# A change to a kernel

A Trainium2 kernel in raw Bass. Each change is traced through the code before it is run; then its result is given, and at the end why.

## The inputs

From the reference program:

~~~python
kernel_name = 'mk_cond_seq_d2_seqx_r2_f8a922'
~~~

The reference program's inputs, by name, type and shape:

~~~text
x: float32 [2, 2048, 512]
cond_256: float32 [2, 128]
L0_cond_norm_w: float32 [512, 128]
L0_cond_up_w: float32 [4096, 512]
L0_cond_down_w: float32 [512, 2048]
L1_cond_Wd: float32 [128, 512]
L1_cond_bd: float32 [128]
L1_cond_Wu: float32 [512, 128]
L1_cond_bu: float32 [512]
L1_cond_Wdd: float32 [65536, 128]
L1_cond_bdd: float32 [65536]
L1_cond_Wdu: float32 [65536, 128]
L1_cond_bdu: float32 [65536]
~~~

## The kernel

This version passes the check below. Parts that the changes do not touch are left out, as marked.

~~~python
from contextlib import ExitStack
import numpy as np
import concourse.bass as bass
from concourse import mybir
from concourse.alu_op_type import AluOpType as ALU
F32 = mybir.dt.float32
F16 = mybir.dt.float16
F8 = mybir.dt.float8e4
I32 = mybir.dt.int32
ACT = mybir.ActivationFunctionType
AX_X = mybir.AxisListType.X
AR = bass.bass_isa.ReduceOp
P = 128
B, S, D = 2, 2048, 512
FF = 2048
H = 128
BN = 128
TB = 512
WIDTHS = [TB] * (B * S // TB - 1) + [TB // 2] * 2
NB = len(WIDTHS)
FIRST = [sum(WIDTHS[:i]) for i in range(NB)]
BATCH = [t // S for t in FIRST]
LT = TB // 2
KD = D // P
NP = FF // P
UW = 2 * P
QG = 4
EPS_RMS = 1e-6
EPS_QUANT = 1e-5
DELTA_SCALE = 0.1
ROUND = 1.5 * 2.0 ** 23
EXP_MASK = 0x7F800000
RSQRT_SEED = 0x5F3759DF
NEWTON = 3
U_EXP, X_EXP = 14, 9
NG_HALF = BN * D // (4 * 512)
NG = 2 * NG_HALF
STEPS = NB * NP
DW_FIRST, DW_LAST = 4, 48
ASSEMBLE = DW_LAST + 1
def groups_of_step(p):
    n = DW_LAST - DW_FIRST + 1
    if not DW_FIRST <= p <= DW_LAST:
        return range(0)
    at = p - DW_FIRST
    return range(at * NG // n, (at + 1) * NG // n)
def adapter_step(i):
    return {0: 52, 1: 58}.get(i, (i + 2) * NP + 2)
def mid_free(n):
    return adapter_step(n) // NP - 1
STAT_PAIR = 10
def aux_plan():
    uses = [("stat", 0), ("scale", 0), ("rs", 0)]
    for p in range(STEPS):
        i, j = divmod(p, NP)
        uses += [("dw", g) for g in groups_of_step(p)]
        if j == STAT_PAIR and i + 1 < NB:
            uses.append(("stat", i + 1))
        for n in range(NB):
            if p == adapter_step(n):
                uses.append(("mid", n))
            if p == adapter_step(n) + 1:
                uses += [("up", n, k) for k in range(KD)]
        if j == NP - 2 and i + 1 < NB:
            uses.append(("rs", i + 1))
        if j == NP - 1:
            if i > 0:
                uses += [("y", i - 1, k) for k in range(KD)]
    uses += [("mid", NB - 2)] + [("up", NB - 2, k) for k in range(KD)]
    uses += [("y", NB - 1, k) for k in range(KD)]
    uses += [("mid", NB - 1)] + [("up", NB - 1, k) for k in range(KD)]
    return {key: n for n, key in enumerate(uses)}
def build(nc, x, cond, norm_w, up_w, down_w, Wd, bd, Wu, bu, Wdd, bdd, Wdu, bdu, out):
    aux = aux_plan()
    aux_keys = list(aux)
    with ExitStack() as ctx:
        def sb(name, shape, dt=F32):
            return ctx.enter_context(nc.sbuf_tensor(name, shape, dt))
        def sem(name):
            return ctx.enter_context(nc.semaphore(name))
# ... lines 81 to 83 left out
        x_sb = sb("x_sb", [P, 4, KD, TB])
# ... lines 85 to 92 left out
        stage = sb("stage", [P, 2, TB])
        l1_wd = sb("l1_wd", [P, B, KD, BN])
        l1_wu = sb("l1_wu", [P, B, D])
        mid = sb("mid", [P, TB])
        hmax = sb("hmax", [P, TB])
        hstep = sb("hstep", [P, TB])
        qscale = sb("qscale", [P, TB])
# ... lines 100 to 102 left out
        bd_sb = sb("bd_sb", [P, 1])
# ... lines 104 to 118 left out
        wmean = sb("wmean", [P, 1])
# ... lines 120 to 122 left out
        rs = sb("rs", [P, 2, KD])
# ... lines 124 to 128 left out
        up_ps = [ctx.enter_context(nc.psum_tensor(f"up_ps{n}", [P, TB], F32)) for n in range(4)]
        aux_ps = [ctx.enter_context(nc.psum_tensor(f"aux_ps{n}", [P, TB], F32)) for n in range(4)]
        def bank(*key):
            return aux_ps[aux[key] % 4]
# ... lines 133 to 136 left out
        s_x = [sem(f"s_load_x{n}") for n in range(4)]
        s_x0 = [sem(f"s_load_first{k}") for k in range(KD)]
        s_move = [sem(f"s_move{n}") for n in range(2)]
        s_store = [sem(f"s_store{n}") for n in range(4)]
        s_zero = sem("s_zero")
        s_const = sem("s_const")
        s_gate = sem("s_gate")
        s_val = sem("s_val")
        s_aux = sem("s_aux")
        s_um = sem("s_um")
        s_uma = sem("s_uma")
        s_umul = sem("s_umul")
        s_uhi = sem("s_uhi")
# ... lines 150 to 165 left out
        s_ma = sem("s_ma")
        s_qm = sem("s_qm")
        s_q = sem("s_q")
        s_x1 = sem("s_x1")
        s_relu = sem("s_relu")
        s_out = sem("s_out")
        s_dabs = sem("s_dabs")
# ... lines 173 to 177 left out
        s_chain = sem("s_chain")
        def aux_ready(eng, *key):
            eng.wait_ge(s_aux, aux[key] + 1)
        def reader_done(key):
            kind, i = key[:2]
            return {
                "scale": (s_cs, 1),
                "stat": (s_ms, i + 1),
                "rs": (s_xs, KD * (i + 1)),
                "dw": (s_stage, i + 1),
                "y": (s_x1, KD * i + key[-1] + 1),
                "mid": (s_relu, i + 1),
                "up": (s_out, KD * i + key[-1] + 1),
            }[kind]
        block = ctx.enter_context(nc.Block())
        def pieces(i, dram, k=None):
            ks = slice(0, KD) if k is None else slice(k, k + 1)
            return [(x_sb[:, i % 4, ks, t:t + LT], dram[(FIRST[i] + t) // LT][:, ks, :])
                    for t in range(0, WIDTHS[i], LT)]
        def moved(i, first=0):
            return 16 * sum(WIDTHS[n] // LT for n in range(first, i + 1) if n % 4 == i % 4)
        @block.sync
        def _(sp):
            def load_u(j):
                if j >= 4:
                    sp.wait_ge(s_ulo, j - 3)
                sp.dma_start(u_raw[:, j % 4, :, :], up_w[j]).then_inc(s_u[j % 4], 16)
            def load_d(n):
                if 2 <= n < 10:
                    sp.wait_ge(s_dabs, n - 1)
                elif n >= 10:
                    sp.wait_ge(s_wq, n - 9)
                sp.dma_start(d_raw[:, n % 2, :], down_w[n % 8]).then_inc(s_d[n % 2], 16)
            def load_w(n):
                if n >= 4:
                    sp.wait_ge(s_aux, aux["dw", (n - 4) // 2] + 1)
                src = Wdd if n < NG else Wdu
                sp.dma_start(w_ring[:, n % 4, :], src[n % NG]).then_inc(s_w[n % 4], 16)
            def load_x(i):
                if i >= 4:
                    sp.wait_ge(s_store[i % 4], moved(i - 4))
                if i == 3:
                    sp.wait_ge(s_wq, 8)
                if i == 0:
                    for k in range(KD):
                        for dst, src in pieces(i, x, k):
                            sp.dma_start(dst, src).then_inc(s_x0[k], 16)
                    return
                for dst, src in pieces(i, x):
                    sp.dma_start(dst, src).then_inc(s_x[i % 4], 16)
            def store(i):
                sp.wait_ge(s_out, KD * (i + 1))
                for src, dst in pieces(i, out):
                    sp.dma_start(dst, src).then_inc(s_store[i % 4], 16)
            load_x(0)
            load_u(0)
            sp.dma_start(norm_raw, norm_w).then_inc(s_small, 16)
            sp.wait_ge(s_zero, 1)
            sp.dma_start(cond_sb[:, 0:B], cond).then_inc(s_small, 16)
            sp.dma_start(bd_sb[:, :], bd).then_inc(s_small, 16)
            sp.dma_start(bu_sb[:, :], bu).then_inc(s_small, 16)
            load_u(1)
            load_u(2)
            for g in groups_of_step(DW_FIRST):
                load_w(2 * g)
                load_w(2 * g + 1)
            for p in range(STEPS):
# ... lines 245 to 255 left out
                if p == DW_LAST:
                    for n, parts in ((2 * NG, (Wd, bdd)), (2 * NG + 1, (Wu, bdu))):
                        sp.wait_ge(s_aux, aux["dw", (n - 4) // 2] + 1)
                        for c, part in enumerate(parts):
                            sp.dma_start(w_ring[:, n % 4, 512 * c:512 * c + 512], part)\
                                .then_inc(s_w[n % 4], 16)
                for n in range(NB):
                    if p == adapter_step(n) + 3:
                        store(n)
                        if n == 0:
                            load_x(4)
                if j == 4 and i + 1 < NB and i + 1 != 4:
                    load_x(i + 1)
            for i in (NB - 2, NB - 1):
                store(i)
            for n in range(4):
                sp.wait_ge(s_store[n], moved(max(range(n, NB, 4))))
        @block.gpsimd
        def _(pool):
            pool.memset(ones[:, :], 1.0).then_inc(s_const, 1)
# ... lines 276 to 293 left out
            pool.wait_ge(s_dsum, 1)
            pool.partition_all_reduce(dsum_all[:, :], dsum[:, :], P, AR.add).then_inc(s_dsuma, 1)
            for i in range(1, NB):
                all_h(i)
        @block.scalar
        def _(act):
            def squares(i):
                w = WIDTHS[i]
                if i:
                    act.wait_ge(s_x[i % 4], moved(i, 1))
                for k in range(KD):
                    if i == 0:
                        act.wait_ge(s_x0[k], moved(0))
                    n = (KD - 1) * i + k - 1
                    if k == 0:
                        if i:
                            act.wait_ge(s_gm, 2 * (i - 1) + 1)
                        dst = work[:, 0:w]
                    else:
                        if k <= 2 and i:
                            act.wait_ge(s_xlo, KD * i)
                        if k > 2:
                            act.wait_ge(s_sqr, n - 1)
                        dst = tmp[:, k % 2, 0:w]
                    act.activation(dst, x_sb[:, i % 4, k, 0:w], ACT.Square).then_inc(s_sq, 1)
            def x_high(i):
                w = WIDTHS[i]
                for k in range(KD):
                    act.wait_ge(s_xs, KD * i + k + 1)
                    act.activation(x_hi[:, k, 0:w], tmp[:, k % 2, 0:w], ACT.Copy)\
                        .then_inc(s_xhi, 1)
            def u_high(j):
                act.wait_ge(s_umul, 3 * j + 1)
                act.activation(u_hi[:, j, :, :], u_raw[:, j % 4, :, :], ACT.Copy,
                               scale=um_mul[:, j:j + 1]).then_inc(s_uhi, 1)
# ... lines 329 to 332 left out
            def stage_group(g):
# ... lines 334 to 339 left out
                for b in range(B):
# ... lines 341 to 343 left out
                    else:
                        dst = l1_wu[g - NG_HALF:g - NG_HALF + 97:32, b, :]
                    act.dma_start(dst, rows).then_inc(s_move[g % 2], 16)
            def adapter_relu(n):
                aux_ready(act, "mid", n)
                if n:
                    aux_ready(act, "up", n - 1, KD - 1)
                w = WIDTHS[n]
                act.wait_ge(s_x1, KD * mid_free(n))
                act.activation(mid[:, 0:w], bank("mid", n)[:, 0:w], ACT.Relu, bias=bd_sb[:, 0:1])\
                    .then_inc(s_relu, 1)
            act.wait_ge(s_const, 1)
            act.activation(ms_half[:, 0:1], ones[:, :], ACT.Gelu).then_inc(s_table, 1)
            squares(0)
            u_high(0)
            x_high(0)
            u_high(1)
            for p in range(STEPS):
                i, j = divmod(p, NP)
                act.wait_ge(s_gate, p + 1)
                if i == 0:
                    act.wait_ge(s_umul, 3 * (j + 1))
                if p >= 2:
                    act.wait_ge(s_h, p - 1)
                w = WIDTHS[i]
                act.activation(gelu[:, p % 2, 0:w], up_ps[2 * (p % 2)][:, 0:w], ACT.Gelu,
# ... lines 370 to 374 left out
                if j > 0:
                    for g in groups_of_step(p - 1):
                        stage_group(g)
                if j == STAT_PAIR - 2 and i + 1 < NB:
                    squares(i + 1)
                for n in range(NB):
                    if p == adapter_step(n) + 1:
                        adapter_relu(n)
                if j == NP - 1 and i + 1 < NB:
                    x_high(i + 1)
                if j == NP - 1:
                    for g in groups_of_step(p):
                        stage_group(g)
            adapter_relu(NB - 2)
            adapter_relu(NB - 1)
        @block.tensor
        def _(pe):
            def take(*key):
                n = aux[key]
                if n >= 4:
                    pe.wait_ge(*reader_done(aux_keys[n - 4]))
                return aux_ps[n % 4]
# ... lines 397 to 421 left out
            def adapter_group(g):
                ps = take("dw", g)
                for q in range(4):
                    n = 2 * g + q // 2
                    if q % 2 == 0:
                        pe.wait_ge(s_w[n % 4], 16 * (n // 4 + 1))
                    mm = pe.matmul(ps[32 * q:32 * q + 32, :], cond_sb[:, :],
                                   w_ring[:, n % 4, 512 * (q % 2):512 * (q % 2) + 512],
                                   start=True, stop=True)
                mm.then_inc(s_aux, 1)
            def stat(i):
                ps = take("stat", i)
                pe.wait_ge(s_sqr, (KD - 1) * (i + 1))
                for t in range(WIDTHS[i] // P):
                    mm = pe.matmul(ps[:, t:t + 1], work[:, P * t:P * t + P], ones[:, :],
                                   start=True, stop=True)
                mm.then_inc(s_aux, 1)
            def spread_rs(i):
                ps = take("rs", i)
                pe.wait_ge(s_rs, i + 1)
                for t in range(WIDTHS[i] // P):
                    mm = pe.transpose(ps[:, P * t:P * t + P],
                                      rs[:, i % 2, t:t + 1].to_broadcast([P, P]), ident[:, :])
                mm.then_inc(s_aux, 1)
            def down(i, k):
# ... lines 447 to 451 left out
                for c in range(NP):
                    mm = pe.matmul(ps[:, 0:w], wq[:, c, P * k:P * k + P], q_sb[:, c, 0:w],
                                   start=(c == 0), stop=(c == NP - 1))
                mm.then_inc(s_aux, 1)
            def last_down(i):
                w = WIDTHS[i]
                banks = [take("y", i, k) for k in range(KD)]
                for c in range(NP):
                    pe.wait_ge(s_q, NP * i + c + 1)
                    for k in range(KD):
                        mm = pe.matmul(banks[k][:, 0:w], wq[:, c, P * k:P * k + P],
                                       q_sb[:, c, 0:w],
                                       start=(c == 0), stop=(c == NP - 1))
                        if c == NP - 1:
                            mm.then_inc(s_aux, 1)
            def adapter_mid(i):
                ps = take("mid", i)
                w = WIDTHS[i]
                pe.wait_ge(s_l1w, 4)
                for k in range(KD):
                    pe.wait_ge(s_x1, KD * i + k + 1)
                    mm = pe.matmul(ps[:, 0:w], l1_wd[:, BATCH[i], k, :], x_sb[:, i % 4, k, 0:w],
                                   start=(k == 0), stop=(k == KD - 1))
                mm.then_inc(s_aux, 1)
            def adapter_up(i):
                pe.wait_ge(s_relu, i + 1)
                for k in range(KD):
                    ps = take("up", i, k)
                    w = WIDTHS[i]
                    pe.matmul(ps[:, 0:w], l1_wu[:, BATCH[i], P * k:P * k + P], mid[:, 0:w],
                              start=True, stop=True).then_inc(s_aux, 1)
            pe.wait_ge(s_const, 3)
            stat(0)
            pe.wait_ge(s_small, 64)
            ps = take("scale", 0)
            for k in range(KD):
                mm = pe.matmul(ps[:, B * k:B * k + B], norm_raw[:, P * k:P * k + P],
                               cond_sb[:, 0:B], start=True, stop=True)
            mm.then_inc(s_aux, 1)
            spread_rs(0)
            for p in range(STEPS):
                i, j = divmod(p, NP)
                pair(p)
                for g in groups_of_step(p):
                    adapter_group(g)
                if j == STAT_PAIR and i + 1 < NB:
                    stat(i + 1)
                for n in range(NB):
                    if p == adapter_step(n):
                        adapter_mid(n)
                    if p == adapter_step(n) + 1:
                        adapter_up(n)
                if j == NP - 2 and i + 1 < NB:
                    spread_rs(i + 1)
                if j == NP - 1:
                    if i > 0:
                        for k in range(KD):
                            down(i - 1, k)
            adapter_mid(NB - 2)
            adapter_up(NB - 2)
            last_down(NB - 1)
            adapter_mid(NB - 1)
            adapter_up(NB - 1)
        @block.vector
        def _(dve):
            links = [0]
            def link(ins):
                ins.then_inc(s_chain, 1)
                links[0] += 1
                dve.wait_ge(s_chain, links[0])
# ... lines 522 to 528 left out
            def u_max(j):
                dve.wait_ge(s_u[j % 4], 16 * (j // 4 + 1))
                dve.tensor_reduce(um[:, j:j + 1],
                                  u_raw[:, j % 4, :, :].rearrange("p k m -> p (k m)"), AX_X,
                                  ALU.max, apply_absolute_value=True).then_inc(s_um, 1)
            def u_scale(j):
                dve.wait_ge(s_uma, j + 1)
                power_of_two(um_pow[:, j:j + 1], um_mul[:, j:j + 1], um_all[:, j:j + 1], U_EXP,
                             lambda ins: ins.then_inc(s_umul, 1))
                for b in range(B):
                    dve.tensor_scalar(unscale[:, b, j:j + 1], um_pow[:, j:j + 1],
                                      2.0 ** -(U_EXP + X_EXP), cs_pow[:, b:b + 1],
                                      ALU.mult, ALU.mult).then_inc(s_umul, 1)
            def u_low(j):
                dve.wait_ge(s_uhi, j + 1)
                dve.wait_ge(s_umul, 3 * j + 1)
                flat = lambda t: t.rearrange("p k m -> p (k m)")
                dve.scalar_tensor_tensor(out=flat(u_lo[:, j, :, :]),
                                         in0=flat(u_raw[:, j % 4, :, :]),
                                         scalar=um_mul[:, j:j + 1], in1=flat(u_hi[:, j, :, :]),
                                         op0=ALU.mult, op1=ALU.subtract).then_inc(s_ulo, 1)
            def condition():
                aux_ready(dve, "scale", 0)
                ins = dve.tensor_scalar(cs[:, :, :].rearrange("p k b -> p (k b)"),
                                        bank("scale", 0)[:, 0:KD * B], 1.0, None, ALU.add)
                ins.then_inc(s_cs, 1)
                dve.wait_ge(s_cs, 1)
                dve.tensor_reduce(cs_max[:, :], cs[:, :, :].rearrange("p k b -> p b k"), AX_X,
                                  ALU.max, apply_absolute_value=True).then_inc(s_cm, 1)
# ... lines 558 to 560 left out
                for b in range(B):
                    link(dve.tensor_scalar(cs_x[:, :, b], cs[:, :, b], cs_mul[:, b:b + 1], None,
                                           ALU.mult))
            def add_squares(i):
                for k in range(1, KD):
                    dve.wait_ge(s_sq, KD * i + k + 1)
                    n = (KD - 1) * i + k
                    if k > 1:
                        dve.wait_ge(s_sqr, n - 1)
                    w = WIDTHS[i]
                    dve.tensor_tensor(work[:, 0:w], work[:, 0:w], tmp[:, k % 2, 0:w], ALU.add)\
                        .then_inc(s_sqr, 1)
# ... lines 573 to 575 left out
                ins = dve.tensor_scalar(ms[:, 0:w], bank("stat", i)[:, 0:w], 1.0 / D, EPS_RMS,
                                        ALU.mult, ALU.add)
# ... lines 578 to 592 left out
                    if n < NEWTON - 1:
                        link(ins)
                ins.then_inc(s_rs, 1)
            def prepare(i, aside=None):
                w = WIDTHS[i]
                aux_ready(dve, "rs", i)
                dve.wait_ge(s_sqr, (KD - 1) * (i + 1))
                if i:
                    dve.wait_ge(s_val, NP * i)
                def low(k):
                    dve.wait_ge(s_xhi, KD * i + k + 1)
                    dve.wait_ge(s_xs, KD * i + k + 1)
                    dve.tensor_tensor(x_lo[:, k, 0:w], tmp[:, k % 2, 0:w], x_hi[:, k, 0:w],
                                      ALU.subtract).then_inc(s_xlo, 1)
                for k in range(KD):
# ... lines 608 to 611 left out
                        scalar=cs_x[:, k, BATCH[i]:BATCH[i] + 1], in1=x_sb[:, i % 4, k, 0:w],
                        op0=ALU.mult, op1=ALU.mult)
                    ins.then_inc(s_xs, 1)
                    if k == 0 and aside:
                        aside()
                    if k >= 1:
                        low(k - 1)
                low(KD - 1)
            def multiply(p):
                i, j = divmod(p, NP)
                dve.wait_ge(s_val, p + 1)
                dve.wait_ge(s_gelu, p + 1)
                if i == 0:
                    dve.wait_ge(s_umul, 3 * (j + 1))
                else:
                    dve.wait_ge(s_q, p + 1 - NP)
                w = WIDTHS[i]
                dve.scalar_tensor_tensor(out=h_sb[:, j, 0:w], in0=up_ps[2 * (p % 2) + 1][:, 0:w],
                                         scalar=unscale[:, BATCH[i], j:j + 1],
                                         in1=gelu[:, p % 2, 0:w], op0=ALU.mult, op1=ALU.mult)\
                    .then_inc(s_h, 1)
# ... lines 633 to 652 left out
            def scales(i):
                w = WIDTHS[i]
                dve.wait_ge(s_ma, i + 1)
                link(dve.tensor_scalar(hstep[:, 0:w], work[:, 0:w], EPS_QUANT, 1.0 / 127.0,
                                       ALU.max, ALU.mult))
                link(dve.reciprocal(qscale[:, 0:w], hstep[:, 0:w]))
            def y_scale(i):
                w = WIDTHS[i]
                if i >= 2:
                    aux_ready(dve, "up", i - 1, KD - 1)
                link(dve.tensor_scalar(mid[:, 0:w], hstep[:, 0:w], wmean[:, 0:1], None, ALU.mult))
            def q_product(i, c):
                w = WIDTHS[i]
                h = h_sb[:, c, 0:w]
                dve.tensor_tensor(h, h, qscale[:, 0:w], ALU.mult).then_inc(s_qm, 1)
            def q_round(i, c):
                w = WIDTHS[i]
                if c == 0 and i:
                    aux_ready(dve, "y", i - 1, KD - 1)
                dve.wait_ge(s_qm, NP * i + c + 1)
                dve.tensor_scalar(q_sb[:, c, 0:w], h_sb[:, c, 0:w], ROUND, -ROUND, ALU.add,
                                  ALU.add).then_inc(s_q, 1)
            def residual(i, k):
                aux_ready(dve, "y", i, k)
                w = WIDTHS[i]
                y, xk = bank("y", i, k)[:, 0:w], x_sb[:, i % 4, k, 0:w]
                link(dve.tensor_tensor(y, y, mid[:, 0:w], ALU.mult))
                dve.tensor_tensor(xk, y, xk, ALU.add).then_inc(s_x1, 1)
            def finish(i, k):
                aux_ready(dve, "up", i, k)
                w = WIDTHS[i]
                xk = x_sb[:, i % 4, k, 0:w]
                dve.scalar_tensor_tensor(out=xk, in0=bank("up", i, k)[:, 0:w],
                                         scalar=bu_sb[:, k:k + 1], in1=xk,
                                         op0=ALU.add, op1=ALU.add).then_inc(s_out, 1)
            def down_mean():
                dve.wait_ge(s_dabs, 8)
# ... lines 690 to 702 left out
            def assemble():
                for n in range(2):
                    dve.wait_ge(s_move[n], 16 * B * NG // 2)
                for n, dst in ((0, l1_wd[:, :, :, :].rearrange("p b k n -> p b (k n)")),
# ... lines 707 to 709 left out
                    for b in range(B):
                        link(dve.tensor_tensor(dst[:, b, :], dst[:, b, :],
                                               w_ring[:, slot, 512:1024], ALU.add))
                        dve.scalar_tensor_tensor(out=dst[:, b, :], in0=dst[:, b, :],
                                                 scalar=DELTA_SCALE, in1=w_ring[:, slot, 0:512],
                                                 op0=ALU.mult, op1=ALU.add).then_inc(s_l1w, 1)
            dve.memset(cond_sb[:, :], 0.0).then_inc(s_zero, 1)
            add_squares(0)
            u_max(0)
            condition()
            rsqrt(0)
            condition_scale()
            u_scale(0)
            u_max(1)
            prepare(0, lambda: u_low(0))
            u_scale(1)
            for p in range(STEPS):
                i, j = divmod(p, NP)
# ... lines 728 to 737 left out
                multiply(p)
                if i == 0 and j + 2 < NP:
                    u_scale(j + 2)
                if j == STAT_PAIR - 2 and i + 1 < NB:
                    add_squares(i + 1)
                if j == STAT_PAIR + 1 and i + 1 < NB:
                    rsqrt(i + 1)
                if j % QG == QG - 1 and j < NP - 1:
                    group_max(i, j // QG)
                if i == 1 and j < 8:
                    down_quantise(j)
                if p == ASSEMBLE:
                    assemble()
                for n in range(NB):
                    if p == adapter_step(n) + 2:
                        for k in range(KD):
                            finish(n, k)
                if j == NP - 1:
                    if i + 1 < NB:
                        prepare(i + 1)
                    group_max(i, j // QG)
                    if i == 0:
                        down_mean()
                    if i > 0:
                        y_scale(i - 1)
                        residual(i - 1, 0)
                    scales(i)
                    if i == 0:
                        down_scale()
                    else:
                        for k in range(1, KD):
                            residual(i - 1, k)
            i = NB - 1
            q_product(i, 0)
            for c in range(NP):
                if c + 1 < NP:
                    q_product(i, c + 1)
                q_round(i, c)
                if 4 <= c < 4 + KD:
                    finish(i - 1, c - 4)
            y_scale(i)
            for k in range(KD):
                residual(i, k)
            for k in range(KD):
                finish(i, k)
def kernel(x, cond_256, L0_cond_norm_w, L0_cond_up_w, L0_cond_down_w, L1_cond_Wd, L1_cond_bd,
           L1_cond_Wu, L1_cond_bu, L1_cond_Wdd, L1_cond_bdd, L1_cond_Wdu, L1_cond_bdu):
    import concourse.bacc as bacc
    from concourse.bass_utils import run_bass_kernel_spmd
    lay = {
        "x": np.asarray(x).reshape(B * S // LT, LT, KD, P).transpose(0, 3, 2, 1),
        "cond": np.asarray(cond_256).T,
        "norm_w": np.asarray(L0_cond_norm_w).T,
        "up_w": np.asarray(L0_cond_up_w).reshape(2, NP, P, KD, P).transpose(1, 4, 3, 0, 2)
# ... lines 792 to 806 left out
    arrays, args = {}, []
    for name, a in lay.items():
        a = np.ascontiguousarray(a)
        arrays[f"in_{name}"] = a
        args.append(nc.dram_tensor(f"in_{name}", a.shape, mybir.dt.from_np(a.dtype),
                                   kind="ExternalInput").ap())
    args.append(nc.dram_tensor("out", (B * S // LT, P, KD, LT), F32, kind="ExternalOutput").ap())
    build(nc, *args)
    got = run_bass_kernel_spmd(nc, [arrays], core_ids=[0]).results[0]["out"]
    return np.ascontiguousarray(got.transpose(0, 3, 2, 1)).reshape(B, S, D)
~~~

## The check

Each version is built for the chip and then run in the instruction-level simulator with its race detector on. The run must end, and the outputs must be finite and agree with the reference within bounds. A version can fail by a data race, a semaphore race, a deadlock, NaN or inf, wrong values, a read of memory that it has not written, or a refusal by the build. The simulator fills memory that was never written with NaN and refuses most reads of bytes that still belong to an earlier tile.

## Change 1, to the kernel above

~~~diff
--- before.py
+++ after.py
@@ -20,7 +20,6 @@
 NB = len(WIDTHS)
 FIRST = [sum(WIDTHS[:i]) for i in range(NB)]
 BATCH = [t // S for t in FIRST]
-LT = TB // 2
 KD = D // P
 NP = FF // P
 UW = 2 * P
@@ -36,39 +35,49 @@
 NG_HALF = BN * D // (4 * 512)
 NG = 2 * NG_HALF
 STEPS = NB * NP
-DW_FIRST, DW_LAST = 4, 48
+EARLY = 2
+DW_FIRST, DW_LAST = 4, 84
 ASSEMBLE = DW_LAST + 1
 def groups_of_step(p):
-    n = DW_LAST - DW_FIRST + 1
     if not DW_FIRST <= p <= DW_LAST:
         return range(0)
-    at = p - DW_FIRST
-    return range(at * NG // n, (at + 1) * NG // n)
-def adapter_step(i):
-    return {0: 52, 1: 58}.get(i, (i + 2) * NP + 2)
-def mid_free(n):
-    return adapter_step(n) // NP - 1
-STAT_PAIR = 10
+    def before(q):
+        q -= q % NP == NP - 1
+        return EARLY + max(q - DW_FIRST, 0) * (NG - EARLY) // (DW_LAST + 1 - DW_FIRST)
+    return range(before(p), before(p + 1))
+PARKED = (0, 1, 2)
+ADAPTER_STEP = {3: ASSEMBLE + 2, 0: ASSEMBLE + 9, 4: 6 * NP + 2, 5: 7 * NP + 2, 6: 8 * NP + 2}
+BACK_STEP = {0: ASSEMBLE + 6, 2: 7 * NP + 6, 1: 8 * NP + 6}
+TAIL = (2, 7, 1, 8)
+ADAPTERS = list(ADAPTER_STEP) + list(TAIL)
+TENANTS = [[("x", 0), ("x", 4), ("x", 8)],
+           [("x", 1), ("x", 5), ("back", 2)],
+           [("x", 2), ("x", 6), ("back", 1)],
+           [("x", 3), ("back", 0), ("x", 7)]]
+FIRST_IN = [1, 0, 0, 0]
+def seat(kind, i):
+    return next((slot, t.index((kind, i))) for slot, t in enumerate(TENANTS) if (kind, i) in t)
+SQUARES = 8
+GROUP_MAX = (3, 7, 13)
+STAT_PAIR = 12
 def aux_plan():
-    uses = [("stat", 0), ("scale", 0), ("rs", 0)]
+    def adapter(n):
+        return [("mid", n)] + [("up", n, k) for k in range(KD)]
+    uses = [("scale", 0), ("stat", 0), ("rs", 0)] + [("dw", g) for g in range(EARLY)]
     for p in range(STEPS):
         i, j = divmod(p, NP)
         uses += [("dw", g) for g in groups_of_step(p)]
         if j == STAT_PAIR and i + 1 < NB:
             uses.append(("stat", i + 1))
-        for n in range(NB):
-            if p == adapter_step(n):
-                uses.append(("mid", n))
-            if p == adapter_step(n) + 1:
-                uses += [("up", n, k) for k in range(KD)]
+        for n, step in ADAPTER_STEP.items():
+            if p == step:
+                uses += adapter(n)
         if j == NP - 2 and i + 1 < NB:
             uses.append(("rs", i + 1))
-        if j == NP - 1:
-            if i > 0:
-                uses += [("y", i - 1, k) for k in range(KD)]
-    uses += [("mid", NB - 2)] + [("up", NB - 2, k) for k in range(KD)]
-    uses += [("y", NB - 1, k) for k in range(KD)]
-    uses += [("mid", NB - 1)] + [("up", NB - 1, k) for k in range(KD)]
+        if j == NP - 1 and i > 0:
+            uses += [("y", i - 1, k) for k in range(KD)]
+    for n in TAIL:
+        uses += adapter(n)
     return {key: n for n, key in enumerate(uses)}
 def build(nc, x, cond, norm_w, up_w, down_w, Wd, bd, Wu, bu, Wdd, bdd, Wdu, bdu, out):
     aux = aux_plan()
@@ -93,7 +102,7 @@
         stage = sb("stage", [P, 2, TB])
         l1_wd = sb("l1_wd", [P, B, KD, BN])
         l1_wu = sb("l1_wu", [P, B, D])
-        mid = sb("mid", [P, TB])
+        yscale = sb("yscale", [P, TB])
         hmax = sb("hmax", [P, TB])
         hstep = sb("hstep", [P, TB])
         qscale = sb("qscale", [P, TB])
@@ -138,11 +147,13 @@
         s_x0 = [sem(f"s_load_first{k}") for k in range(KD)]
         s_move = [sem(f"s_move{n}") for n in range(2)]
         s_store = [sem(f"s_store{n}") for n in range(4)]
+        s_last_store = sem("s_last_store")
         s_zero = sem("s_zero")
         s_const = sem("s_const")
         s_gate = sem("s_gate")
         s_val = sem("s_val")
         s_aux = sem("s_aux")
+        s_last = sem("s_last")
         s_um = sem("s_um")
         s_uma = sem("s_uma")
         s_umul = sem("s_umul")
@@ -166,6 +177,7 @@
         s_ma = sem("s_ma")
         s_qm = sem("s_qm")
         s_q = sem("s_q")
+        s_y = sem("s_y")
         s_x1 = sem("s_x1")
         s_relu = sem("s_relu")
         s_out = sem("s_out")
@@ -180,22 +192,28 @@
             eng.wait_ge(s_aux, aux[key] + 1)
         def reader_done(key):
             kind, i = key[:2]
+            def position(n):
+                return ADAPTERS.index(n) if n in ADAPTERS else 0
             return {
                 "scale": (s_cs, 1),
                 "stat": (s_ms, i + 1),
                 "rs": (s_xs, KD * (i + 1)),
                 "dw": (s_stage, i + 1),
                 "y": (s_x1, KD * i + key[-1] + 1),
-                "mid": (s_relu, i + 1),
-                "up": (s_out, KD * i + key[-1] + 1),
+                "mid": (s_relu, position(i) + 1),
+                "up": (s_out, KD * position(i) + key[-1] + 1),
             }[kind]
         block = ctx.enter_context(nc.Block())
-        def pieces(i, dram, k=None):
-            ks = slice(0, KD) if k is None else slice(k, k + 1)
-            return [(x_sb[:, i % 4, ks, t:t + LT], dram[(FIRST[i] + t) // LT][:, ks, :])
-                    for t in range(0, WIDTHS[i], LT)]
-        def moved(i, first=0):
-            return 16 * sum(WIDTHS[n] // LT for n in range(first, i + 1) if n % 4 == i % 4)
+        def arrived(kind, i):
+            slot, n = seat(kind, i)
+            return s_x[slot], 16 * (n + 1 - FIRST_IN[slot])
+        def left(kind, i):
+            slot, n = seat(kind, i)
+            return s_store[slot], 16 * (n + 1)
+        def on_chip(kind, i):
+            return x_sb[:, seat(kind, i)[0], :, 0:WIDTHS[i]]
+        def in_dram(dram, i):
+            return dram[:, :, FIRST[i]:FIRST[i] + WIDTHS[i]]
         @block.sync
         def _(sp):
             def load_u(j):
@@ -213,30 +231,38 @@
                     sp.wait_ge(s_aux, aux["dw", (n - 4) // 2] + 1)
                 src = Wdd if n < NG else Wdu
                 sp.dma_start(w_ring[:, n % 4, :], src[n % NG]).then_inc(s_w[n % 4], 16)
-            def load_x(i):
-                if i >= 4:
-                    sp.wait_ge(s_store[i % 4], moved(i - 4))
-                if i == 3:
+            def load(kind, i):
+                slot, n = seat(kind, i)
+                if n:
+                    sp.wait_ge(*left(*TENANTS[slot][n - 1]))
+                if (kind, i) == ("x", 3):
                     sp.wait_ge(s_wq, 8)
-                if i == 0:
-                    for k in range(KD):
-                        for dst, src in pieces(i, x, k):
-                            sp.dma_start(dst, src).then_inc(s_x0[k], 16)
-                    return
-                for dst, src in pieces(i, x):
-                    sp.dma_start(dst, src).then_inc(s_x[i % 4], 16)
+                if kind == "back":
+                    sp.wait_ge(*left("x", i))
+                    sp.dma_start(on_chip(kind, i), in_dram(out, i)).then_inc(s_x[slot], 16)
+                else:
+                    sp.dma_start(on_chip(kind, i), in_dram(x, i)).then_inc(s_x[slot], 16)
+            def load_first():
+                for k in range(KD):
+                    sp.dma_start(on_chip("x", 0)[:, k, :], in_dram(x, 0)[:, k, :])\
+                        .then_inc(s_x0[k], 16)
+            def park(i):
+                sp.wait_ge(s_x1, KD * (i + 1))
+                sp.dma_start(in_dram(out, i), on_chip("x", i)).then_inc(left("x", i)[0], 16)
             def store(i):
-                sp.wait_ge(s_out, KD * (i + 1))
-                for src, dst in pieces(i, out):
-                    sp.dma_start(dst, src).then_inc(s_store[i % 4], 16)
-            load_x(0)
-            load_u(0)
+                tenant = ("back" if i in PARKED else "x", i)
+                sp.wait_ge(s_out, KD * (ADAPTERS.index(i) + 1))
+                sp.dma_start(in_dram(out, i), on_chip(*tenant)).then_inc(left(*tenant)[0], 16)
+            load_first()
             sp.dma_start(norm_raw, norm_w).then_inc(s_small, 16)
             sp.wait_ge(s_zero, 1)
             sp.dma_start(cond_sb[:, 0:B], cond).then_inc(s_small, 16)
             sp.dma_start(bd_sb[:, :], bd).then_inc(s_small, 16)
             sp.dma_start(bu_sb[:, :], bu).then_inc(s_small, 16)
+            load_u(0)
             load_u(1)
+            for n in range(2 * EARLY):
+                load_w(n)
             load_u(2)
             for g in groups_of_step(DW_FIRST):
                 load_w(2 * g)
@@ -259,17 +285,27 @@
                         for c, part in enumerate(parts):
                             sp.dma_start(w_ring[:, n % 4, 512 * c:512 * c + 512], part)\
                                 .then_inc(s_w[n % 4], 16)
-                for n in range(NB):
-                    if p == adapter_step(n) + 3:
+                if j == 2 and i - 2 in PARKED:
+                    park(i - 2)
+                if j == 4 and i + 1 < NB:
+                    load("x", i + 1)
+                for n in ADAPTERS:
+                    if p == ADAPTER_STEP.get(n, STEPS) + 3:
                         store(n)
-                        if n == 0:
-                            load_x(4)
-                if j == 4 and i + 1 < NB and i + 1 != 4:
-                    load_x(i + 1)
-            for i in (NB - 2, NB - 1):
-                store(i)
-            for n in range(4):
-                sp.wait_ge(s_store[n], moved(max(range(n, NB, 4))))
+                    if p == BACK_STEP.get(n):
+                        load("back", n)
+            for n in TAIL[:-1]:
+                store(n)
+            n = TAIL[-1]
+            for k in range(KD):
+                sp.wait_ge(s_out, KD * (NB - 1) + k + 1)
+                sp.dma_start(in_dram(out, n)[:, k, :], on_chip("x", n)[:, k, :])\
+                    .then_inc(s_last_store, 16)
+            for slot, tenants in enumerate(TENANTS):
+                if tenants[-1][1] == n:
+                    sp.wait_ge(s_last_store, 16 * KD)
+                else:
+                    sp.wait_ge(*left(*tenants[-1]))
         @block.gpsimd
         def _(pool):
             pool.memset(ones[:, :], 1.0).then_inc(s_const, 1)
@@ -297,13 +333,13 @@
                 all_h(i)
         @block.scalar
         def _(act):
-            def squares(i):
-                w = WIDTHS[i]
-                if i:
-                    act.wait_ge(s_x[i % 4], moved(i, 1))
-                for k in range(KD):
+            def squares(i, ks):
+                w = WIDTHS[i]
+                for k in ks:
                     if i == 0:
-                        act.wait_ge(s_x0[k], moved(0))
+                        act.wait_ge(s_x0[k], 16)
+                    elif k == 0:
+                        act.wait_ge(*arrived("x", i))
                     n = (KD - 1) * i + k - 1
                     if k == 0:
                         if i:
@@ -345,19 +381,21 @@
                         dst = l1_wu[g - NG_HALF:g - NG_HALF + 97:32, b, :]
                     act.dma_start(dst, rows).then_inc(s_move[g % 2], 16)
             def adapter_relu(n):
+                a = ADAPTERS.index(n)
                 aux_ready(act, "mid", n)
-                if n:
-                    aux_ready(act, "up", n - 1, KD - 1)
+                if a >= 2:
+                    aux_ready(act, "up", ADAPTERS[a - 2], KD - 1)
                 w = WIDTHS[n]
-                act.wait_ge(s_x1, KD * mid_free(n))
-                act.activation(mid[:, 0:w], bank("mid", n)[:, 0:w], ACT.Relu, bias=bd_sb[:, 0:1])\
-                    .then_inc(s_relu, 1)
+                act.activation(stage[:, a % 2, 0:w], bank("mid", n)[:, 0:w], ACT.Relu,
+                               bias=bd_sb[:, 0:1]).then_inc(s_relu, 1)
             act.wait_ge(s_const, 1)
             act.activation(ms_half[:, 0:1], ones[:, :], ACT.Gelu).then_inc(s_table, 1)
-            squares(0)
+            squares(0, range(KD))
             u_high(0)
             x_high(0)
             u_high(1)
+            for g in range(EARLY):
+                stage_group(g)
             for p in range(STEPS):
                 i, j = divmod(p, NP)
                 act.wait_ge(s_gate, p + 1)
@@ -375,18 +413,18 @@
                 if j > 0:
                     for g in groups_of_step(p - 1):
                         stage_group(g)
-                if j == STAT_PAIR - 2 and i + 1 < NB:
-                    squares(i + 1)
-                for n in range(NB):
-                    if p == adapter_step(n) + 1:
+                if 0 <= j - SQUARES < KD - 1 and i + 1 < NB:
+                    squares(i + 1, range(2) if j == SQUARES else (j - SQUARES + 1,))
+                for n, step in ADAPTER_STEP.items():
+                    if p == step + 1:
                         adapter_relu(n)
                 if j == NP - 1 and i + 1 < NB:
                     x_high(i + 1)
                 if j == NP - 1:
                     for g in groups_of_step(p):
                         stage_group(g)
-            adapter_relu(NB - 2)
-            adapter_relu(NB - 1)
+            for n in TAIL:
+                adapter_relu(n)
         @block.tensor
         def _(pe):
             def take(*key):
@@ -455,7 +493,7 @@
                 mm.then_inc(s_aux, 1)
             def last_down(i):
                 w = WIDTHS[i]
-                banks = [take("y", i, k) for k in range(KD)]
+                banks = up_ps
                 for c in range(NP):
                     pe.wait_ge(s_q, NP * i + c + 1)
                     for k in range(KD):
@@ -463,32 +501,39 @@
                                        q_sb[:, c, 0:w],
                                        start=(c == 0), stop=(c == NP - 1))
                         if c == NP - 1:
-                            mm.then_inc(s_aux, 1)
+                            mm.then_inc(s_last, 1)
             def adapter_mid(i):
+                kind = "back" if i in PARKED else "x"
                 ps = take("mid", i)
                 w = WIDTHS[i]
                 pe.wait_ge(s_l1w, 4)
+                if kind == "back":
+                    pe.wait_ge(*arrived(kind, i))
                 for k in range(KD):
-                    pe.wait_ge(s_x1, KD * i + k + 1)
-                    mm = pe.matmul(ps[:, 0:w], l1_wd[:, BATCH[i], k, :], x_sb[:, i % 4, k, 0:w],
+                    if kind == "x":
+                        pe.wait_ge(s_x1, KD * i + k + 1)
+                    mm = pe.matmul(ps[:, 0:w], l1_wd[:, BATCH[i], k, :], on_chip(kind, i)[:, k, :],
                                    start=(k == 0), stop=(k == KD - 1))
                 mm.then_inc(s_aux, 1)
             def adapter_up(i):
-                pe.wait_ge(s_relu, i + 1)
+                a = ADAPTERS.index(i)
+                w = WIDTHS[i]
+                pe.wait_ge(s_relu, a + 1)
                 for k in range(KD):
                     ps = take("up", i, k)
-                    w = WIDTHS[i]
-                    pe.matmul(ps[:, 0:w], l1_wu[:, BATCH[i], P * k:P * k + P], mid[:, 0:w],
+                    pe.matmul(ps[:, 0:w], l1_wu[:, BATCH[i], P * k:P * k + P], stage[:, a % 2, 0:w],
                               start=True, stop=True).then_inc(s_aux, 1)
             pe.wait_ge(s_const, 3)
-            stat(0)
             pe.wait_ge(s_small, 64)
             ps = take("scale", 0)
             for k in range(KD):
                 mm = pe.matmul(ps[:, B * k:B * k + B], norm_raw[:, P * k:P * k + P],
                                cond_sb[:, 0:B], start=True, stop=True)
             mm.then_inc(s_aux, 1)
+            stat(0)
             spread_rs(0)
+            for g in range(EARLY):
+                adapter_group(g)
             for p in range(STEPS):
                 i, j = divmod(p, NP)
                 pair(p)
@@ -496,10 +541,10 @@
                     adapter_group(g)
                 if j == STAT_PAIR and i + 1 < NB:
                     stat(i + 1)
-                for n in range(NB):
-                    if p == adapter_step(n):
+                for n, step in ADAPTER_STEP.items():
+                    if p == step:
                         adapter_mid(n)
-                    if p == adapter_step(n) + 1:
+                    if p == step + 1:
                         adapter_up(n)
                 if j == NP - 2 and i + 1 < NB:
                     spread_rs(i + 1)
@@ -507,11 +552,11 @@
                     if i > 0:
                         for k in range(KD):
                             down(i - 1, k)
-            adapter_mid(NB - 2)
-            adapter_up(NB - 2)
-            last_down(NB - 1)
-            adapter_mid(NB - 1)
-            adapter_up(NB - 1)
+            for n in TAIL:
+                if n == TAIL[-2]:
+                    last_down(NB - 1)
+                adapter_mid(n)
+                adapter_up(n)
         @block.vector
         def _(dve):
             links = [0]
@@ -561,8 +606,8 @@
                 for b in range(B):
                     link(dve.tensor_scalar(cs_x[:, :, b], cs[:, :, b], cs_mul[:, b:b + 1], None,
                                            ALU.mult))
-            def add_squares(i):
-                for k in range(1, KD):
+            def add_squares(i, ks):
+                for k in ks:
                     dve.wait_ge(s_sq, KD * i + k + 1)
                     n = (KD - 1) * i + k
                     if k > 1:
@@ -593,7 +638,7 @@
                     if n < NEWTON - 1:
                         link(ins)
                 ins.then_inc(s_rs, 1)
-            def prepare(i, aside=None):
+            def prepare(i, aside={}):
                 w = WIDTHS[i]
                 aux_ready(dve, "rs", i)
                 dve.wait_ge(s_sqr, (KD - 1) * (i + 1))
@@ -612,10 +657,10 @@
                         scalar=cs_x[:, k, BATCH[i]:BATCH[i] + 1], in1=x_sb[:, i % 4, k, 0:w],
                         op0=ALU.mult, op1=ALU.mult)
                     ins.then_inc(s_xs, 1)
-                    if k == 0 and aside:
-                        aside()
                     if k >= 1:
                         low(k - 1)
+                    if k in aside:
+                        aside[k]()
                 low(KD - 1)
             def multiply(p):
                 i, j = divmod(p, NP)
@@ -658,9 +703,7 @@
                 link(dve.reciprocal(qscale[:, 0:w], hstep[:, 0:w]))
             def y_scale(i):
                 w = WIDTHS[i]
-                if i >= 2:
-                    aux_ready(dve, "up", i - 1, KD - 1)
-                link(dve.tensor_scalar(mid[:, 0:w], hstep[:, 0:w], wmean[:, 0:1], None, ALU.mult))
+                link(dve.tensor_scalar(yscale[:, 0:w], hstep[:, 0:w], wmean[:, 0:1], None, ALU.mult))
             def q_product(i, c):
                 w = WIDTHS[i]
                 h = h_sb[:, c, 0:w]
@@ -672,16 +715,28 @@
                 dve.wait_ge(s_qm, NP * i + c + 1)
                 dve.tensor_scalar(q_sb[:, c, 0:w], h_sb[:, c, 0:w], ROUND, -ROUND, ALU.add,
                                   ALU.add).then_inc(s_q, 1)
-            def residual(i, k):
-                aux_ready(dve, "y", i, k)
-                w = WIDTHS[i]
-                y, xk = bank("y", i, k)[:, 0:w], x_sb[:, i % 4, k, 0:w]
-                link(dve.tensor_tensor(y, y, mid[:, 0:w], ALU.mult))
-                dve.tensor_tensor(xk, y, xk, ALU.add).then_inc(s_x1, 1)
+            def residual_product(i, k):
+                w = WIDTHS[i]
+                if i == NB - 1:
+                    dve.wait_ge(s_last, k + 1)
+                    y = up_ps[k][:, 0:w]
+                else:
+                    aux_ready(dve, "y", i, k)
+                    y = bank("y", i, k)[:, 0:w]
+                dve.tensor_tensor(y, y, yscale[:, 0:w], ALU.mult).then_inc(s_y, 1)
+                return y
+            def residual(i, ks):
+                y = residual_product(i, ks[0])
+                for k in ks:
+                    ahead = residual_product(i, k + 1) if k + 1 in ks else None
+                    xk = on_chip("x", i)[:, k, :]
+                    dve.wait_ge(s_y, KD * i + k + 1)
+                    dve.tensor_tensor(xk, y, xk, ALU.add).then_inc(s_x1, 1)
+                    y = ahead
             def finish(i, k):
                 aux_ready(dve, "up", i, k)
                 w = WIDTHS[i]
-                xk = x_sb[:, i % 4, k, 0:w]
+                xk = on_chip("back" if i in PARKED else "x", i)[:, k, :]
                 dve.scalar_tensor_tensor(out=xk, in0=bank("up", i, k)[:, 0:w],
                                          scalar=bu_sb[:, k:k + 1], in1=xk,
                                          op0=ALU.add, op1=ALU.add).then_inc(s_out, 1)
@@ -714,14 +769,13 @@
                                                  scalar=DELTA_SCALE, in1=w_ring[:, slot, 0:512],
                                                  op0=ALU.mult, op1=ALU.add).then_inc(s_l1w, 1)
             dve.memset(cond_sb[:, :], 0.0).then_inc(s_zero, 1)
-            add_squares(0)
+            add_squares(0, range(1, KD))
+            condition()
             u_max(0)
-            condition()
-            rsqrt(0)
             condition_scale()
             u_scale(0)
-            u_max(1)
-            prepare(0, lambda: u_low(0))
+            rsqrt(0)
+            prepare(0, {0: lambda: u_low(0), 1: lambda: u_max(1)})
             u_scale(1)
             for p in range(STEPS):
                 i, j = divmod(p, NP)
@@ -738,54 +792,54 @@
                 multiply(p)
                 if i == 0 and j + 2 < NP:
                     u_scale(j + 2)
-                if j == STAT_PAIR - 2 and i + 1 < NB:
-                    add_squares(i + 1)
+                if 1 <= j - SQUARES < KD and i + 1 < NB:
+                    add_squares(i + 1, (j - SQUARES,))
                 if j == STAT_PAIR + 1 and i + 1 < NB:
                     rsqrt(i + 1)
-                if j % QG == QG - 1 and j < NP - 1:
-                    group_max(i, j // QG)
+                if j in GROUP_MAX:
+                    group_max(i, GROUP_MAX.index(j))
                 if i == 1 and j < 8:
                     down_quantise(j)
                 if p == ASSEMBLE:
                     assemble()
-                for n in range(NB):
-                    if p == adapter_step(n) + 2:
+                for n, step in ADAPTER_STEP.items():
+                    if p == step + 2:
                         for k in range(KD):
                             finish(n, k)
                 if j == NP - 1:
                     if i + 1 < NB:
                         prepare(i + 1)
-                    group_max(i, j // QG)
+                    group_max(i, NP // QG - 1)
                     if i == 0:
                         down_mean()
-                    if i > 0:
-                        y_scale(i - 1)
-                        residual(i - 1, 0)
-                    scales(i)
-                    if i == 0:
+                        scales(i)
                         down_scale()
                     else:
-                        for k in range(1, KD):
-                            residual(i - 1, k)
+                        y_scale(i - 1)
+                        residual(i - 1, range(0, 1))
+                        scales(i)
+                        residual(i - 1, range(1, KD))
             i = NB - 1
             q_product(i, 0)
             for c in range(NP):
                 if c + 1 < NP:
                     q_product(i, c + 1)
                 q_round(i, c)
-                if 4 <= c < 4 + KD:
-                    finish(i - 1, c - 4)
+                for a in range(2):
+                    if c - 6 - 5 * a in (0, 1):
+                        for k in (0, 1):
+                            finish(TAIL[a], 2 * (c - 6 - 5 * a) + k)
             y_scale(i)
-            for k in range(KD):
-                residual(i, k)
-            for k in range(KD):
-                finish(i, k)
+            residual(i, range(KD))
+            for n in TAIL[2:]:
+                for k in range(KD):
+                    finish(n, k)
 def kernel(x, cond_256, L0_cond_norm_w, L0_cond_up_w, L0_cond_down_w, L1_cond_Wd, L1_cond_bd,
            L1_cond_Wu, L1_cond_bu, L1_cond_Wdd, L1_cond_bdd, L1_cond_Wdu, L1_cond_bdu):
     import concourse.bacc as bacc
     from concourse.bass_utils import run_bass_kernel_spmd
     lay = {
-        "x": np.asarray(x).reshape(B * S // LT, LT, KD, P).transpose(0, 3, 2, 1),
+        "x": np.asarray(x).reshape(B * S, KD, P).transpose(2, 1, 0),
         "cond": np.asarray(cond_256).T,
         "norm_w": np.asarray(L0_cond_norm_w).T,
         "up_w": np.asarray(L0_cond_up_w).reshape(2, NP, P, KD, P).transpose(1, 4, 3, 0, 2)
@@ -810,7 +864,7 @@
         arrays[f"in_{name}"] = a
         args.append(nc.dram_tensor(f"in_{name}", a.shape, mybir.dt.from_np(a.dtype),
                                    kind="ExternalInput").ap())
-    args.append(nc.dram_tensor("out", (B * S // LT, P, KD, LT), F32, kind="ExternalOutput").ap())
+    args.append(nc.dram_tensor("out", (P, KD, B * S), F32, kind="ExternalOutput").ap())
     build(nc, *args)
     got = run_bass_kernel_spmd(nc, [arrays], core_ids=[0]).results[0]["out"]
-    return np.ascontiguousarray(got.transpose(0, 3, 2, 1)).reshape(B, S, D)
+    return np.ascontiguousarray(got.transpose(2, 1, 0)).reshape(B, S, D)
~~~

### Trace

1. The diff, hunk by hunk.
- Constants: `LT` goes; `EARLY`, a new `groups_of_step`, `ADAPTER_STEP`, `BACK_STEP`, `TAIL`, `TENANTS`, `SQUARES`, `GROUP_MAX` arrive; `STAT_PAIR` is 12.
- `aux_plan`: scale comes before stat, two early dw groups are added, and `adapter(n)` lists mid plus four ups together.
- Buffers: `mid` becomes `yscale`; relu output goes to `stage`.
- Semaphores: `s_last_store`, `s_last`, `s_y`; `reader_done` uses a position in `ADAPTERS`.
- SP: `load`, `park`, `store`, back loads, a split last store.
- ACT: squares spread over steps, early staging, relu into `stage[:, a % 2]`.
- PE: `last_down` into `up_ps`, a new adapter schedule.
- DVE: squares spread, group 2 at j=13, residual pipelined over `s_y`, new finish order.
- Host: x and out laid out as [P, KD, B*S].

2. Numbers. NB = 9 (seven of 512, two of 256), NP = 16, STEPS = 144, NG = 64. `DW_LAST` = 84, so `ASSEMBLE` = 85. `ADAPTER_STEP` = {3: 87, 0: 94, 4: 98, 5: 114, 6: 130}. `BACK_STEP` = {0: 91, 2: 118, 1: 134}. `ADAPTERS` = [3, 0, 4, 5, 6, 2, 7, 1, 8].

3. dw groups. before(4) = 2, before(5) = 2, before(6) = 3, so step 4 has none and step 5 has group 2. before(84) = 2 + 4960//81 = 63 and before(85) = 64, so group 63 runs at step 84. For j=14, before(p+1) falls back to before(p), which is empty; j=15 takes up to two. The early groups are 0 and 1. All 64 appear once. ACT stages the last at step 85, and `assemble` on DVE follows `multiply(85)`, the same distance as before. `stage_group` and `assemble` are partly left out.

4. Start order. PE runs scale, stat 0, rs 0, dw 0, dw 1, and the plan lists `("scale", 0), ("stat", 0), ("rs", 0)` and then the early groups. dw 1 has index 4 and waits for `(s_cs, 1)`, given by `condition()`, which waits only for scale. `stat(0)` needs `s_sqr` 3 from `add_squares(0, range(1, KD))`, the first DVE work after the memset. `load_w(0..3)` has no wait. This start closes, apart from the Pool lines left out.

5. x slots. The unchanged reads `x_sb[:, i % 4, ...]` need x i in slot i%4: the tenants give 0,1,2,3,0,1,2,3,0, which agrees. Is a slot refilled too early? x4 at p=52 waits for `s_store[0]` 16 from `park(0)` at p=34, after residual 0 at p=31. x5 (68) follows park 1 (50); x6 (84) follows park 2 (66). back 0 (91) waits for store(3), issued at p=90, and also for park 0. x7 (100) waits for store(0), issued at 97. Arrival counts: slot 0 gives x4 16 and x8 32, matching `FIRST_IN[0] = 1`; slot 3 gives 16, 32, 48. Each slot's transfers follow one another, so two DMAs in flight never share a slot semaphore, the hazard the Trainium skill describes in "DMA: Bandwidth & Descriptors". `left` and `arrived` close this.

6. Squares. ACT does k=0,1 at j=8, k=2 at 9, k=3 at 10; DVE adds at j=9, 10, 11. k=3 reuses tmp[1] and waits for `s_sqr` 3i+1, the add of k=1. PE reads `work` at j=12, and rsqrt at 13 precedes group 2 at 13, the old relation shifted. `group_max` is partly left out; the visible order is kept.

7. `stage` for relu. a=0 writes slot 0 after aux mid 3; PE issued mid 3 after `s_l1w` 4, which DVE gives after the `s_move` waits. So the staging DMAs have ended. For a >= 2, `aux_ready(act, "up", ADAPTERS[a - 2], KD - 1)` shows that the slot has been read. Closed.

8. Aux plan against PE execution around adapters. The plan at p == step says `uses += adapter(n)`: mid and all four ups. PE says `if p == step: adapter_mid(n)` and `if p == step + 1: adapter_up(n)`. Question: does any other bank use fall between mid and up? For step 87 (j=7) the ups are at 88 (j=8): no dw after 84, no stat, no rs between. For 98, 114, 130 (j=2), the ups are at j=3: nothing between. For adapter 0, step 94 = 5*16 + 14, so j = NP - 2 and i = 5.

9. Step 94 by hand. Let m be the plan index of ("mid", 0). The plan appends mid m, ups m+1 to m+4, then, by `if j == NP - 2 and i + 1 < NB`, ("rs", 6) at m+5. PE executes `pair(94)`, `adapter_mid(0)`, then in the same trip `spread_rs(6)`, and only in trip 95 `adapter_up(0)`.
In `spread_rs(6)`, `take("rs", 6)` has n = m+5 and runs `pe.wait_ge(*reader_done(aux_keys[n - 4]))`. Key m+1 is ("up", 0, 0). `position(0)` is 1, so the wait is `s_out >= 4*1 + 0 + 1 = 5`.

10. Who raises `s_out` to 5? Only `finish` increments it. `finish(3, k)` at DVE step 89 gives 4. The next is `finish(0, 0)` at DVE step 96 (`p == step + 2`). Before that, DVE must pass step 95, where `multiply(95)` waits for `s_val` 96 and `prepare(6)` waits `aux_ready(dve, "rs", 6)`, that is, `s_aux >= m+6`. The latter value cannot come: PE has given m+1 and stands at the rs take. Even by itself, `finish(0, 0)` needs `s_aux >= m+2`, from a matmul PE has not reached. Could some other engine raise `s_aux` or `s_out`? The printed increments of `s_aux` are all PE's and those of `s_out` are DVE's. The cycle is PE (rs take) → DVE finish(0,0) → DVE prepare(6) → PE.

11. Does PE surely reach step 94? back 0 must arrive: store(3) at SP step 90 needs `s_out` 4, present after DVE step 89. `adapter_mid(0)` has bank m, freed by key m-4, which is ("up", 3, 0) when stat 6 (p=92) lies between: after mid 3 and ups 3 at 87/88 comes only stat 6, so m-1 is stat 6 and m-4 is ("up", 3, 1). Correcting the first name: the reader is ("up", 3, 1), waiting for `s_out` 2, already met. So PE passes mid and blocks at rs.

12. Remaining places. `residual` waits `s_y` 4i+k+1, in production order; the next product reads a different bank. `last_down` writes `up_ps` after `s_q` counts that follow every multiply; its reader waits for `s_last`. For the tail, plan order is 2, 7, 1, 8 with `last_down` outside aux, and `finish` runs in that order. Host transposes invert each other: (2,1,0) in and out. None of these offers an earlier fault.

13. Weighing. One certain fault was found: in step 94 the bank plan puts the ups ahead of rs 6 but PE meets rs 6 first, and the bank's previous planned reader is in its own future. It holds on every schedule, because each engine's waits are in program order. No race or value fault in the printed lines precedes it. The forecast is that the run stops with PE waiting for `s_out` 5, DVE near step 95 and the others behind them.

Verdict before the run: it deadlocks (chance of passing: 3 in 100).

### Result

The version deadlocked.

~~~text
DeadlockException: Deadlock detected!
simulate(): machine quiescent with 9 timeline(s) still parked — deadlock:
  Core 0: DVE waits for PE, PE waits for DVE.
  Core 0: DVE is stuck at I-8252 (EventSemaphore, just before kernel.py:674): s_val (Sem129) is 95 and must be >= 96. PE I-4966 (Matmult, kernel.py:448) would add 1, but comes 28 instructions after I-4936, where PE is stuck; 48 more instructions would add to it.
  Core 0: PE is stuck at I-4936 (EventSemaphore, just before kernel.py:481): s_out (Sem158) is 4 and must be >= 5. DVE I-8312 (TensorScalarPtr, kernel.py:740) would add 1, but comes 36 instructions after I-8252, where DVE is stuck; 31 more instructions would add to it.
  Core 0: PL is stuck at I-487 (PartitionAllReduce, kernel.py:323): s_m (Sem151) is 5 and must be >= 6. DVE I-8278 (TensorTensor, kernel.py:692) would add 1, but comes 16 instructions after I-8252, where DVE is stuck; 3 more instructions would add to it.
  Core 0: ACT is stuck at I-1341 (EventSemaphore, just before kernel.py:407): s_gate (Sem128) is 95 and must be >= 96. PE I-4953 (Matmult, kernel.py:448) would add 1, but comes 16 instructions after I-4936, where PE is stuck; 48 more instructions would add to it.
  Core 0: SP is stuck at I-399 (DMACopy, kernel.py:255): s_out (Sem158) is 4 and must be >= 8. DVE I-8312 (TensorScalarPtr, kernel.py:740) would add 1, but comes 36 instructi
~~~

## Trying a fix

Steps 9 and 10 found it. PE's line (`s_out` 4, needs 5) is `spread_rs(6)` waiting for ("up", 0, 0). DVE's line (`s_val` 95, needs 96) is `multiply(95)`, ahead of that `finish`. The finish must fall by DVE step 94, so adapter 0 starts at 92.

~~~diff
--- before.py
+++ after.py
@@ -47,5 +47,5 @@
     return range(before(p), before(p + 1))
 PARKED = (0, 1, 2)
-ADAPTER_STEP = {3: ASSEMBLE + 2, 0: ASSEMBLE + 9, 4: 6 * NP + 2, 5: 7 * NP + 2, 6: 8 * NP + 2}
+ADAPTER_STEP = {3: ASSEMBLE + 2, 0: ASSEMBLE + 7, 4: 6 * NP + 2, 5: 7 * NP + 2, 6: 8 * NP + 2}
 BACK_STEP = {0: ASSEMBLE + 6, 2: 7 * NP + 6, 1: 8 * NP + 6}
 TAIL = (2, 7, 1, 8)
~~~

Plan and PE now agree: stat 6, mid 0 at 92, ups at 93, rs 6 at 94. `finish(0, k)` runs at DVE step 94, needing only `pair(94)`, already issued. ("up", 0, 2) waits for `s_ms` 7 from `rsqrt(6)` at 93, which needs no up. Back 0, loaded at SP step 91, only delays PE. Later adapters and the tail recount cleanly; the remaining risk is a hidden race or value fault after step 94. Chance of passing: 85 in 100.

The patched version passed the check.

The pass confirms that starting adapter 0 at step 92 removes the cycle, and the check found no second fault; the patched version was not run on a chip. The try also rests on lines left out: the body of `pair` and the head of SP's loop. It cures, giving up two steps between the load of back 0 and mid 0. "must fall by DVE step 94" binds only while the ups precede rs 6; "needing only `pair(94)`" omits the ups of 93. `aux_plan` still lists mid and ups at one step.

## Why change 1 failed

The deciding rule is in the code: `take` waits for the reader of the use four places earlier in the plan, and `aux_ready` counts uses in plan order, so PE's order must match the plan, and the reader that a take awaits must not lie behind PE work that follows that take.

A chip would hang too, since the cycle lies in semaphore waits (not run).

The kernel before change 1 listed mid and ups at separate steps, as PE executes them.

The trace in hindsight. The forecast was right, by the real cause; steps 8 to 10 decided it. Step 11 first says the bank is "freed by key m-4, which is ("up", 3, 0)"; the key is `("up", 3, 1)`, corrected in the same step. Step 10 closes its cycle through "DVE prepare(6)"; DVE stops earlier, at `multiply(95)`, whose wait that step names only in passing. Steps 3, 4 and 6 lean on left-out lines of `assemble`, `stage_group`, `group_max` and Pool. The failing run stopped before the tail of step 12; the patched version ran through it and passed.

To carry over. When a plan maps uses to rotating banks and a multi-use entry is listed at one step but executed over two, check whether another use executes between its parts, and which reader that use's take then waits for.
